# A change to a kernel

A Trainium2 kernel in Tile. Each change is traced through the code before it is run; then its result is given, and at the end why.

## The inputs

The reference program's inputs, by name, type and shape:

~~~text
L0_attn_hidden_states: float32 [8, 256, 128]
L0_attn_Wq: float32 [256, 128]
L0_attn_Wk: float32 [256, 128]
L0_attn_Wv: float32 [1024, 128]
L0_attn_Wo: float32 [128, 1024]
L0_attn_g_weight: float32 [64]
L0_ffn_gate_w: float32 [2, 128]
L0_ffn_w1: float32 [2, 128, 512]
L0_ffn_b1: float32 [2, 512]
L0_ffn_w2: float32 [2, 512, 128]
L0_ffn_b2: float32 [2, 128]
L0_ffn_sw1: float32 [128, 512]
L0_ffn_sb1: float32 [512]
L0_ffn_sw2: float32 [512, 128]
L0_ffn_sb2: float32 [128]
L1_attn_W_qkv: float32 [128, 384]
L1_attn_W_o: float32 [128, 128]
L1_ffn_Wg: float32 [8, 128]
L1_ffn_W1: float32 [8, 256, 128]
L1_ffn_W2: float32 [8, 256, 128]
L1_ffn_W3: float32 [8, 128, 256]
~~~

## The kernel

This version passes the check below. Parts that the changes do not touch are left out, as marked.

~~~python
import math
from contextlib import ExitStack
import numpy as np
import concourse.bass as bass
import concourse.tile as tile
from concourse import mybir
from concourse.masks import make_identity
from concourse._compat import with_exitstack
F32 = mybir.dt.float32
BF16 = mybir.dt.bfloat16
I32 = mybir.dt.int32
AF = mybir.ActivationFunctionType
ALU = mybir.AluOpType
AX = mybir.AxisListType
P = 128
B, T, D = 8, 256, 128
NT = B * T // P
TG = 4
NG = NT // TG
GW = TG * P
NH = 16
FD = 16
HD = 64
DH = 8
HID = 512
E, F = 8, 256
NFC = E * F // P
SN = 2 * TG + E - 1
SW = D + 2
SC = 3 * P
NEG = -1e30
LN_EPS = 1e-5
RMS_EPS = 1e-5
HEADS = [8 * f + 2 * i + j for f in range(2) for j in range(2) for i in range(4)]
# ... lines 35 to 83 left out
):
    nc = tc.nc
    early = ExitStack()
    dram = ctx.enter_context(tc.tile_pool(name="dram", bufs=1, space=bass.MemoryType.DRAM))
    cpool = ctx.enter_context(tc.tile_pool(name="const", bufs=1))
    xpool = ctx.enter_context(tc.tile_pool(name="x", bufs=6))
    gpool = ctx.enter_context(tc.tile_pool(name="group", bufs=2))
    hpool = ctx.enter_context(tc.tile_pool(name="hidden", bufs=4))
    spool = ctx.enter_context(tc.tile_pool(name="stat", bufs=4))
    first = ExitStack()
    w0pool = first.enter_context(tc.tile_pool(name="first", bufs=1, side="right"))
    layer0 = ExitStack()
    wpool = layer0.enter_context(tc.tile_pool(name="work", bufs=3))
    lpool = layer0.enter_context(tc.tile_pool(name="layer0", bufs=2))
    ps_a = early.enter_context(tc.tile_pool(name="ps_a", bufs=2, space=bass.MemoryType.PSUM))
    ps_m = early.enter_context(tc.tile_pool(name="ps_m", bufs=2, space=bass.MemoryType.PSUM))
    def m_bank(name):
        return ps_m.tile([P, 512], F32, tag="m", name=name)
    turns = [m_bank, m_bank]
    def bank(name):
        f = turns.pop(0)
        turns.append(f)
        return f(name)
    def load(src, cols, name, eng, pool=cpool):
        t = pool.tile([src.shape[0], cols], F32, tag=name, name=name, bufs=1)
        eng.dma_start(t, src)
        return t
    def load_x(g):
        t = xpool.tile([P, TG, D], F32, tag="x", name=f"x0_{g}")
        nc.sync.dma_start(
            t, x[g * GW : (g + 1) * GW, :].rearrange("(t p) d -> p t d", p=P)
        )
        return t
    def load_xt(g):
        t = lpool.tile([P, GW], F32, tag="xt", name=f"xt_{g}", bufs=NG)
        nc.sync.dma_start(t, xt[:, g * GW : (g + 1) * GW])
        return t
# ... lines 121 to 125 left out
    wo_raw = hpool.tile([P, 8 * D], F32, tag="hid", name="wo_raw")
# ... lines 127 to 137 left out
    ident = cpool.tile([P, P], F32, tag="ident", name="ident")
    make_identity(nc, ident)
    ident_bf = cpool.tile([P, P], BF16, tag="ident_bf", name="ident_bf")
    nc.vector.tensor_copy(ident_bf, ident)
    def blocks(name, inside, outside, lower):
        t = wpool.tile([P, SC], F32, tag="at", name=name)
# ... lines 144 to 155 left out
    causal = lpool.tile([P, 2 * P], F32, tag="causal", name="causal", bufs=1)
# ... lines 157 to 160 left out
    mask = cpool.tile([P, 4 * P], BF16, tag="mask", name="mask")
    for j in range(4):
        nc.vector.tensor_copy(mask[:, j * P : (j + 1) * P], neg[:, 0:P])
    before = cpool.tile([P, P], BF16, tag="before", name="before")
# ... lines 165 to 174 left out
    ones_bf = cpool.tile([P, P], BF16, tag="ones_bf", name="ones_bf")
    nc.gpsimd.memset(ones_bf, 1.0)
    slots = [
        dram.tile([SN * P, SW], F32, tag=f"slots{g}", name=f"slots{g}") for g in range(NG)
    ]
    answers = [
        dram.tile([2 * GW, D], F32, tag=f"answers{g}", name=f"answers{g}") for g in range(NG)
    ]
    empty = cpool.tile([P, SW], F32, tag="empty", name="empty")
    nc.gpsimd.memset(empty, 0.0)
    nc.gpsimd.memset(empty[:, D + 1 : D + 2], 1e6)
    for t in slots:
        nc.sync.dma_start(
            t.rearrange("(t p) w -> p t w", p=P),
            empty.unsqueeze(1).broadcast_to([P, SN, SW]),
        )
    def column(name, value):
        t = cpool.tile([P, 1], F32, tag=name, name=name)
        nc.gpsimd.memset(t, value)
        return t
# ... lines 195 to 197 left out
    wo_sb = lpool.tile([P, 8, D], F32, tag="wo", name="wo_sb", bufs=1)
# ... lines 199 to 201 left out
    ones3 = cpool.tile([3, 1], F32, tag="ones3", name="ones3")
    nc.gpsimd.memset(ones3, 1.0)
    b2col = cpool.tile([P, 1], F32, tag="b2col", name="b2col")
    gcol = cpool.tile([P, 1], F32, tag="gcol", name="gcol")
    gdiff = cpool.tile([P, P], F32, tag="gdiff", name="gdiff")
    def network_constants():
        pb = bank("pb")
        nc.tensor.matmul(pb[:, 0:1], b2_sb, ones3, start=True, stop=True)
        nc.vector.tensor_copy(b2col, pb[:, 0:1])
        nc.vector.tensor_sub(gcol, sml[:, S_GW : S_GW + 1], sml[:, S_GW + 1 : S_GW + 2])
        nc.vector.tensor_copy(gdiff, gcol.broadcast_to([P, P]))
    def transposed(src, name, eng, pbank=None, dst=None):
        pt = (pbank or bank)(f"pt_{name}")
        for t in range(TG):
            nc.tensor.transpose(pt[:, t * P : (t + 1) * P], src[:, t, :], ident)
        if dst is None:
            dst = gpool.tile([P, GW], F32, tag="xT", name=f"xT_{name}")
        if eng is nc.scalar:
            nc.scalar.copy(dst, pt)
        else:
            nc.vector.tensor_copy(dst, pt)
        return dst
    def layernorm(r, name, y=None):
        return scaled_rows(r, name, spreads(r, name), y)
    def spreads(r, name):
        n = r.shape[1]
        mv = spool.tile([P, n, 2], F32, tag="mv", name=f"mv_{name}")
        for t in range(n):
            st = spool.tile([P, 6], F32, tag="bn", name=f"bn_{name}_{t}")
            nc.vector.bn_stats(st, r[:, t, :])
            nc.vector.bn_aggr(mv[:, t, :], st)
        sd = spool.tile([P, n], F32, tag="sd", name=f"sd_{name}")
        nc.scalar.activation(sd, mv[:, :, 1], AF.Sqrt, bias=eps_ln)
        rs = spool.tile([P, n], F32, tag="rs", name=f"rs_{name}")
        nc.vector.reciprocal(rs, sd)
        return mv, rs
    def scaled_rows(r, name, spread, y=None):
        mv, rs = spread
        n = r.shape[1]
        if y is None:
            y = xpool.tile([P, n, D], F32, tag="x", name=f"x_{name}")
        for t in range(n):
            nc.vector.tensor_scalar(
                y[:, t, :],
                r[:, t, :],
                mv[:, t, 0:1],
                rs[:, t : t + 1],
                ALU.subtract,
                ALU.mult,
            )
        return y
    SQ_SCALE = 0.25 * math.sqrt(0.5)
    def attention0():
        two = cst[:, C_TWO : C_TWO + 32]
        sel = cst[:, C_SEL : C_SEL + P]
        xsum = spool.tile([P, B], F32, tag="xsum", name="xsum", bufs=1)
        vsum = spool.tile([P, 8, B], F32, tag="vsum", name="vsum", bufs=1)
        rsT = [
            lpool.tile([P, 512], F32, tag=f"rsT{i}", name=f"rsT{i}", bufs=1) for i in range(2)
# ... lines 261 to 264 left out
        def project(g):
            xT = xts[g]
            qTs[g] = lpool.tile([P, 2, GW], F32, tag="qT", name=f"qT_{g}")
            kTs[g] = gpool.tile([P, 4, GW], F32, tag="kT", name=f"kT_{g}")
            vs[g] = [
                hpool.tile([P, 2, NH * HD], F32, tag="hid", name=f"v_{g}_{s}") for s in range(2)
            ]
            def queries(f):
                pq = bank(f"pq_{g}_{f}")
                nc.tensor.matmul(
                    pq, wqk_sb[:, f * P : (f + 1) * P], xT, start=True, stop=True
                )
                nc.scalar.copy(qTs[g][:, f, :], pq)
            def keys(f):
                pk = bank(f"pk_{g}_{f}")
                nc.tensor.matmul(
                    pk, wqk_sb[:, (2 + f) * P : (3 + f) * P], xT, start=True, stop=True
                )
                for j in range(2):
                    nc.vector.tensor_scalar_mul(
                        kTs[g][:, 2 * f + j, :], pk, cst[:, C_M2 + j : C_M2 + j + 1]
                    )
            def values(t, hf):
                pv = bank(f"pv_{g}_{t}_{hf}")
                w = slice(hf * 512, (hf + 1) * 512)
                nc.tensor.matmul(
                    pv, xT[:, t * P : (t + 1) * P], wv_sb[:, w], start=True, stop=True
                )
                nc.scalar.copy(vs[g][t // 2][:, t % 2, w], pv)
# ... lines 294 to 318 left out
        def scores(n):
# ... lines 320 to 322 left out
            ps = ps_q.tile([P, 4, 512], F32, tag="q", name=f"s_{n}")
# ... lines 324 to 340 left out
            at = wpool.tile([P, 4, SC], F32, tag="at", name=f"at_{n}")
# ... lines 342 to 351 left out
        def attend0(n):
            b, s = n // 4, n % 4
            at, v = ats.pop(n), vs[b // 2][b % 2]
            py = ps_a.tile([P, 2, 2, P], F32, tag="a", name=f"py_{n}")
# ... lines 356 to 377 left out
            y = lpool.tile([P, 2, 2, P], F32, tag="y", name=f"y_{n}", bufs=11)
# ... lines 379 to 384 left out
            y2 = lpool.tile([P, 512], F32, tag="y2", name=f"y2_{n}", bufs=4)
# ... lines 386 to 388 left out
        def norms(b):
# ... lines 390 to 394 left out
            st = lpool.tile([P, 512], F32, tag="st", name=f"st_{b}", bufs=1)
            nc.vector.transpose(st, pm)
            sd = spool.tile([P, 16, 2], F32, tag="sdr", name=f"sdr_{b}")
# ... lines 398 to 406 left out
            rs = lpool.tile([P, 512], F32, tag="rs", name=f"rs_{b}", bufs=1)
            nc.vector.transpose(rs, rt)
            rs0[b] = rs
        def spread(b):
            rows = dram.tile([2, 4, 512], F32, tag="norms", name=f"nr_{b}", bufs=2)
            t = lpool.tile([P, 4, 512], F32, tag="bc", name=f"bc_{b}")
            for j in range(2):
                nc.sync.dma_start(rows[j], rs0[b][j:P:32, :])
            for j in range(2):
                nc.sync.dma_start(
                    t[j * HD : (j + 1) * HD], rows[j : j + 1].broadcast_to([HD, 4, 512])
                )
            for s in range(4):
                rs0[b, s] = t[:, s, :]
        def scaled(b, s):
            if b == B - 1:
                pb = bank(f"pbc_{b}{s}")
                r = slice(32 * s, 32 * s + 32)
                nc.tensor.matmul(pb, sel[r, :], rs0[b][r, :], start=True, stop=True)
            else:
                pb = rs0[b, s]
            yn = ys.pop(4 * b + s)
            nc.vector.tensor_mul(yn, yn, pb)
            ys[b, s] = yn.rearrange("p (c t) -> p c t", c=2)
        def outputs(b, q):
# ... lines 432 to 443 left out
            if t == 0:
                rs0["r", g] = gpool.tile([P, TG, D], F32, tag="r", name=f"r0_{g}")
# ... lines 446 to 449 left out
        def drain():
            t = [hpool.tile([P, 4, GW], F32, tag="hid", name=f"f0_{i}") for i in range(2)]
# ... lines 452 to 454 left out
            def buf(name, _):
                if name in at:
                    return at[name]
                used["hq"] += 1
                return ring[used["hq"] % 4]
            def pbank(_):
                if not ps:
                    ps.append(ps_q.tile([P, 4, 512], F32, tag="q", name="pf0"))
                used["ps"] += 1
                return ps[0][:, used["ps"] % 3, :]
# ... lines 465 to 509 left out
    def ffn0(g, buf, pbank, obank, even):
        got, hq = {}, {}
        def turn():
            got["x"] = transposed(xs[g], f"f{g}", nc.scalar)
        def split():
            pd = bank(f"pd_{g}")
            nc.tensor.matmul(pd, gdiff, got["x"], start=True, stop=True)
            got[0] = buf("x0T", g)
            nc.vector.scalar_tensor_tensor(
                got[0], pd, 0.0, got["x"], ALU.is_ge, ALU.mult
            )
            got[1] = buf("x1T", g)
            nc.gpsimd.tensor_sub(got[1], got["x"], got[0])
# ... lines 523 to 538 left out
        def down(n):
            k = (8 + n) % 12
            if n == 0:
                got["o"] = obank(f"pf_{g}")
            nc.tensor.matmul(
                got["o"],
                w2_sb[:, k * P : (k + 1) * P],
                hq.pop(n),
                start=(n == 0),
                stop=(n == 11),
            )
        def back():
            got["y"] = buf("hq", f"{g}_y")
            nc.scalar.activation(got["y"], got["o"], AF.Identity, bias=b2col)
        def ended():
            pt = pbank(f"pb_{g}")
            for t in range(TG):
                w = slice(t * P, (t + 1) * P)
                nc.tensor.transpose(pt[:, w], got["y"][:, w], ident)
            r = got["r"] = gpool.tile([P, TG, D], F32, tag="r", name=f"r1_{g}")
            nc.vector.tensor_add(r, pt.rearrange("p (t d) -> p t d", t=TG), xs[g])
            got["s"] = spreads(r, f"f{g}")
        def normed():
            xs[g] = scaled_rows(got["r"], f"f{g}", got["s"])
# ... lines 563 to 566 left out
    def in_line(lists):
        out = lists[0][:4]
        for i, pieces in enumerate(lists):
            body, ends = pieces[4:-2], pieces[-2:]
            if i + 1 < len(lists):
                after = lists[i + 1]
                body = body[:-4] + after[0:1] + body[-4:] + after[1:3]
                ends = ends[:1] + after[3:4] + ends[1:]
            out += body + ends
        return out
    def mid(name, g):
        return midpool.tile(
            [P, GW], F32, tag=name, name=f"{name}_{g}", bufs=3 if name == "hq" else 1
        )
    def o_bank(name):
        return ps_o.tile([P, 512], F32, tag="o", name=name)
    def a_bank(name):
        return ps_a.tile([P, 2, T], F32, tag="a", name=name).rearrange("p a t -> p (a t)")
    def q_bank(name):
        return ps_q.tile([P, 2, 512], F32, tag="q", name=name)[:, 0, :]
    def mid_done():
        nonlocal mpool
        mid_pools.close()
        first.close()
        mpool = ctx.enter_context(tc.tile_pool(name="layer2", bufs=2, side="right", reuse_waits="tile"))
        turns.append(o_bank)
    slot, later = [0], None
    def second_half():
        fixed, queue = {}, []
        def at(s, *piece):
            fixed.setdefault(s, []).append(piece)
# ... lines 598 to 601 left out
        maxima = [
            lpool.tile([P, 2, P], F32, tag=f"mx{i}", name=f"mx{i}", bufs=1) for i in range(2)
# ... lines 604 to 607 left out
        for i in range(2):
            t = lpool.tile([P, TG, NH, 32], F32, tag=f"vaug{i}", name=f"vaug{i}", bufs=1)
# ... lines 610 to 612 left out
        def pairs(name):
            return [
                ps_q.tile([P, 2, 512], F32, tag="q", name=f"{name}_{h}") for h in range(2)
            ]
        def inputs(g):
            rot = {}
            def turn():
                rot["x"] = transposed(xs[g], f"b{g}", nc.scalar)
                qT = lpool.tile([P, 2, GW], F32, tag="rq", name=f"rq_{g}")
                kT = gpool.tile([P, 4, GW], F32, tag="kT", name=f"kr_{g}")
                state[g] = qT, kT, vaug[g % 2]
            def rotated(n, part):
# ... lines 625 to 629 left out
                t = lpool.tile([P, 2, T], F32, tag="part", name=f"part_{g}_{n}{part}")
# ... lines 631 to 639 left out
                if part == 1:
                    full = lpool.tile([P, GW], F32, tag="rk", name=f"rk_{g}_{n}", bufs=1)
# ... lines 642 to 646 left out
                qT, kT, _ = state[g]
                if n == 0:
                    for j, rows_kept in enumerate((high, low)):
                        nc.scalar.activation(qT[:, j, :], rot[0], AF.Copy, scale=rows_kept)
                else:
                    for j in range(4):
                        nc.scalar.activation(
                            kT[:, j, :],
                            rot[1],
                            AF.Identity,
                            scale=cst[:, C_M4 + j : C_M4 + j + 1],
                            bias=cst[:, C_ONE + j : C_ONE + j + 1],
                        )
            def values():
                pv = bank(f"pw_{g}")
                for t in range(TG):
                    nc.tensor.matmul(
                        pv[:, t * P : (t + 1) * P],
                        rot["x"][:, t * P : (t + 1) * P],
                        wqkv_sb[:, 2 * P : 3 * P],
                        start=True,
                        stop=True,
                    )
                nc.scalar.copy(
                    vaug[g % 2][:, :, :, 0:DH].rearrange("p t h d -> p (t h) d"),
                    pv.rearrange("p (n d) -> p n d", d=DH),
                )
            s = 12 * g - 12
            at(s, turn)
            for n in range(2):
                at(s + 1 + 2 * n, rotated, 1 - n, 0)
                at(s + 1 + 2 * n, rotated, 1 - n, 1)
                at(s + 2 + 2 * n, masked, 1 - n)
            at(s + 6, values)
        def largest(b, part):
            qT, kT, _ = state[b // 2]
            c = (b % 2) * T
            ps = pairs(f"sa_{b}{part}")
            js = slice(0, 4) if part == 0 else slice(2 * part - 2, 2 * part)
            n_low = (3, 2, 1)[part]
            q = slice(c, c + P) if part == 0 else slice(c + P, c + T)
            k = slice(c, c + P) if part == 0 else slice(c, c + T)
            for i, r in enumerate(rows):
                o = ps[i // 2][:, i % 2, :]
                nc.tensor.matmul(
                    o.rearrange("p (j k) -> p j k", j=js.stop - js.start)[:, :n_low, :],
                    qT[r, 0, q],
                    kT[r, js.start : js.start + n_low, k],
                    start=True,
                    stop=False,
                )
            for i, r in enumerate(rows):
                if part == 1:
                    break
                o = ps[i // 2][:, i % 2, :]
                nc.tensor.matmul(
                    o.rearrange("p (j k) -> p j k", j=js.stop - js.start)[:, n_low, :],
                    qT[r, 1, q],
                    kT[r, 3, k],
                    start=False,
                    stop=False,
                )
            for i in range(4):
                o = ps[i // 2][:, i % 2, :]
                if part == 0:
                    nc.tensor.matmul(o, ident_bf, mask, start=False, stop=True)
                else:
                    nc.tensor.matmul(
                        o.rearrange("p (j k) -> p j k", j=2)[:, :, P : 2 * P],
                        ident_bf,
                        mask[:, 0 : 2 * P].rearrange("p (j k) -> p j k", j=2),
                        start=False,
                        stop=True,
                    )
            mx = maxima[b % 2][:, min(part, 1), :].rearrange("p (i r) -> p i r", r=32)
            for h in range(2):
                nc.vector.tensor_reduce(
                    mx[:, 2 * h : 2 * h + 2, 3 * js.start : 3 * js.stop - 2 : 3],
                    ps[h].rearrange("p i (j k) -> p i j k", j=js.stop - js.start),
                    AX.X,
                    ALU.max,
                    negate=True,
                )
        def turn_maxima(b):
            pt = bank(f"pmx_{b}")
            for q in range(2):
                nc.tensor.transpose(pt[:, q * P : (q + 1) * P], maxima[b % 2][:, q, :], ident)
            qT, c = state[b // 2][0], (b % 2) * T
            qms[b] = lpool.tile([P, 2, T], F32, tag="qm", name=f"qm_{b}")
            for j, rows_free in enumerate((low, high)):
                nc.vector.scalar_tensor_tensor(
                    qms[b][:, j, :],
                    pt[:, :T],
                    rows_free,
                    qT[:, j, c : c + T],
                    ALU.mult,
                    ALU.add,
                )
        def weights(b, part):
            kT = state[b // 2][1]
            c = (b % 2) * T
            ps = pairs(f"sb_{b}{part}")
            n = 2 if part < 2 else 4
            k = slice(c, c + P) if part < 2 else slice(c + P, c + T)
            q = slice(0, T) if part < 2 else slice(P, T)
            wd = T if part < 2 else P
            for jj in range(n):
                j = jj + (2 * part if part < 2 else 0)
                for i, r in enumerate(rows):
                    nc.tensor.matmul(
                        ps[i // 2][:, i % 2, jj * wd : (jj + 1) * wd],
                        kT[r, j, k],
                        qms[b][r, j // 3, q],
                        start=True,
                        stop=True,
                    )
            pr = hpool.tile([P, 4, 512], F32, tag="hid", name=f"pr_{b}{part}")
            for h in range(2):
                w = pr[:, 2 * h : 2 * h + 2, :]
                nc.scalar.activation(w, ps[h], AF.Exp)
                d = w.rearrange("p i (j q) -> p (i j) q", q=wd)[:, :, 0:P]
                last = nc.gpsimd.affine_select(
                    out=d,
                    in_=d,
                    compare_op=ALU.is_ge,
                    fill=0.0,
                    base=0,
                    pattern=[[0, 2 * n], [1, P]],
                    channel_multiplier=-1,
                )
            prs[b, part] = pr
            return last
        def attend1(b, j):
            va = state[b // 2][2]
            t, jp, jj = 2 * (b % 2), j // 2, j % 2
            if jj == 0:
                pas[b] = ps_a.tile([P, 2, T], F32, tag="a", name=f"pa_{b}{jp}")
            pa = pas[b]
            for m in range(2):
                for i, r in enumerate(rows):
                    nc.tensor.matmul(
                        pa[r, jj, :] if m == 0 else pa[r, jj, P:T],
                        va[:, t + m, 4 * i + j, :],
                        prs[b, jp][:, i, jj * T : (jj + 1) * T]
                        if m == 0
                        else prs[b, 2][:, i, j * P : (j + 1) * P],
                        start=(m == 0),
                        stop=(m == 1),
                    )
            if j == 0:
                ysb[b] = lpool.tile([P, 4, T], F32, tag="ya", name=f"ya_{b}", bufs=1)
            if jj == 1:
                nc.scalar.copy(ysb[b][:, 2 * jp : 2 * jp + 2, :], pa)
        def turned(b, q):
            pt = bank(f"pyt_{b}{q}")
            for j in range(4):
                nc.tensor.transpose(
                    pt[:, j * P : (j + 1) * P], ysb[b][:, j, q * P : (q + 1) * P], ident
                )
            heads = pt.rearrange("p (n r) -> p n r", r=32)
            den = spool.tile([P, NH, 1], F32, tag="den", name=f"den_{b}{q}")
            nc.vector.reciprocal(den, heads[:, :, DH : DH + 1])
            if q == 0:
                aug[b] = lpool.tile([P, 2, D], F32, tag="y1", name=f"y1_{b}")
            nc.vector.tensor_mul(
                aug[b][:, q, :].rearrange("p (n d) -> p n d", d=DH),
                heads[:, :, 0:DH],
                den.broadcast_to([P, NH, DH]),
            )
        def back1(b):
            y = aug.pop(b)
            pt = bank(f"pyu_{b}")
            for q in range(2):
                nc.tensor.transpose(pt[:, q * P : (q + 1) * P], y[:, q, :], ident)
            yTs[b] = lpool.tile([P, T], F32, tag="y1T", name=f"y1T_{b}")
            nc.scalar.copy(yTs[b], pt[:, :T])
        def ended1(b):
            g, s = b // 2, b % 2
            yT = yTs.pop(b)
            po = bank(f"pz_{b}")
            for q in range(2):
                nc.tensor.matmul(
                    po[:, q * P : (q + 1) * P],
                    yT[:, q * P : (q + 1) * P],
                    wo1_sb,
                    start=True,
                    stop=True,
                )
            if s == 0:
                rs[g] = gpool.tile([P, TG, D], F32, tag="r", name=f"r2_{g}")
            nc.vector.tensor_add(
                rs[g][:, 2 * s : 2 * s + 2, :],
                po[:, : 2 * P].rearrange("p (q d) -> p q d", q=2),
                xs[g][:, 2 * s : 2 * s + 2, :],
            )
            if s == 1:
                at(6 * (b + 2) + 4, normed1, g, spreads(rs[g], f"b{g}"))
        def normed1(g, spread):
            pay = [
                route.tile([P, TG, SW], F32, tag=f"pay{r}", name=f"pay{g}{r}") for r in range(2)
            ]
            xs[g] = scaled_rows(rs[g], f"b{g}", spread, pay[0][:, :, 0:D])
            nc.scalar.copy(pay[1][:, :, 0:D], xs[g])
            routed(g, pay, 12 * g + 22)
        nets, slot_is = {}, {}
        def routed(g, pay, s):
            turn, scores, chances, count, places = gates(g, xs[g], pay)
            def placed():
                slot_is[g], nets[g] = places()
            late = g == NG - 1
            for i, piece in zip((1, 2, 3, 4, 5) if late else (2, 3, 4, 5, 7), (turn, scores, count, placed, chances)):
                at(s + i, piece)
            for t in range(TG):
                at(s + (6 + t // 2 if late else 8 + t), sent, g, pay, t)
            at(s + (9 if late else 12), begun, g)
        def sent(g, pay, t):
            for r in range(2):
                i = nc.gpsimd.indirect_dma_start(
                    out=slots[g],
                    out_offset=bass.IndirectOffsetOnAxis(
                        ap=slot_is[g][:, t, r : r + 1], axis=0
                    ),
                    in_=pay[r][:, t, :],
                    in_offset=None,
                )
                apart(i, f"slots{g}")
        def begun(g):
            pieces = networks(g, nets[g])
            i = max(len(queue) - 8, 0)
            queue[i:i] = pieces[:2]
            queue.extend(pieces[2:] if i else [(None,)] * 4 + pieces[2:])
        for g in range(NG):
            inputs(g)
        for b in range(B):
            at(6 * (b + 1) + 5, turned, b, 0)
            at(6 * (b + 1) + 5, turned, b, 1)
            at(6 * (b + 2) + 2, back1, b)
            at(6 * (b + 2) + 3, ended1, b)
        queue += in_line(
            [ffn0(g, mid, bank, o_bank, lambda _: slot[0] % 2 == 0) for g in range(1, NG)]
        )
        s = -14
        while s < 6 * B or fixed or queue:
            slot[0] = s
            b, k = s // 6, s % 6
            if s == FREE:
                mid_done()
            if s == LATE:
                turns.extend([a_bank, q_bank, q_bank])
            if 0 <= b < B:
                if k == 0:
                    turn_maxima(b)
            if k % 2 == 0 and 0 <= b + 1 < B:
                largest(b + 1, k // 2)
            if k % 2 == 1 and 0 <= b < B:
                weights(b, k // 2)
            for f, *a in fixed.pop(s, ()):
                f(*a)
            n, left = 0, len(queue)
            if s < FREE and left:
                ends = [i for i, f in enumerate(queue) if f[0].__name__ == "normed"]
                n = -(-(ends[0] + 1) // (12 * (NG - len(ends)) - 13 - s))
            elif s < LATE:
                n = 2 - s % 2
            elif s < LAST:
                n = -(-left // (LAST - s))
            else:
                n = 6
            for _ in range(min(n, len(queue))):
                f, *a = queue.pop(0)
                if f is not None:
                    f(*a)
            if 1 <= k <= 4 and 0 <= b - 1 < B:
                attend1(b - 1, k - 1)
            s += 1
    def gates(g, x3, pay):
        got = {}
        def turn():
            dst = route.tile([P, GW], F32, tag="gT", name=f"gT_{g}", bufs=1)
            got["xT"] = transposed(x3, f"g{g}", nc.scalar, dst=dst)
        def scores():
            pg = bank(f"pe_{g}")
            for t in range(TG):
                nc.tensor.matmul(
                    pg[:, E * t : E * (t + 1)],
                    got["xT"][:, t * P : (t + 1) * P],
                    sml[:, S_WG : S_WG + E],
                    start=True,
                    stop=True,
                )
            got["ranks"] = ranks(g, pg)
        def count():
            got["counts"] = counts(g, got["ranks"][2])
        return (
            turn,
            scores,
            lambda: chances(g, *got["ranks"], pay),
            count,
            lambda: places(g, got["counts"], got["ranks"][3]),
        )
    def ranks(g, pg):
        s = spool.tile([P, TG, E], F32, tag="gs", name=f"gs_{g}")
        nc.vector.tensor_copy(s.rearrange("p t e -> p (t e)"), pg[:, : E * TG])
        shape = [P, TG, E, E]
        other = s.unsqueeze(2).broadcast_to(shape)
        own = s.unsqueeze(3).broadcast_to(shape)
        gt = spool.tile(shape, F32, tag="gt", name=f"gt_{g}", bufs=1)
        nc.vector.tensor_tensor(gt, other, own, ALU.is_gt)
        ge = spool.tile(shape, F32, tag="ge", name=f"ge_{g}", bufs=1)
        nc.vector.tensor_tensor(ge, other, own, ALU.is_ge)
        ge_f = ge.rearrange("p t a b -> p t (a b)")
        nc.vector.tensor_mul(
            ge_f,
            ge_f,
            cst[:, C_TRI : C_TRI + E * E].unsqueeze(1).broadcast_to([P, TG, E * E]),
        )
        nc.vector.tensor_max(gt, gt, ge)
        rank = spool.tile([P, TG, E], F32, tag="rank", name=f"rank_{g}")
        nc.vector.tensor_reduce(rank, gt, AX.X, ALU.add)
        chosen = route.tile([P, TG + 1, E], BF16, tag="chosen", name=f"chosen_{g}")
        nc.gpsimd.memset(chosen[:, TG, :], 0.0)
        nc.vector.tensor_single_scalar(chosen[:, 0:TG, :], rank, 2.0, op=ALU.is_lt)
        ranked = route.tile([P, TG, 2, E], F32, tag="ranked", name=f"ranked_{g}")
        for n in range(2):
            nc.vector.tensor_single_scalar(ranked[:, :, n, :], rank, float(n), op=ALU.is_equal)
        return s, rank, chosen, ranked
    def chances(g, s, rank, chosen, ranked, pay):
        top = spool.tile([P, TG, 1], F32, tag="top", name=f"top_{g}")
        nc.vector.tensor_reduce(top, s, AX.X, ALU.max)
        nc.vector.tensor_sub(s, s, top.broadcast_to([P, TG, E]))
        ex = spool.tile([P, TG, E], F32, tag="ex", name=f"ex_{g}")
        nc.scalar.activation(ex, s, AF.Exp)
        num = spool.tile([P, TG, E], F32, tag="num", name=f"num_{g}")
        nc.vector.scalar_tensor_tensor(num, rank, 2.0, ex, ALU.is_lt, ALU.mult)
        den = spool.tile([P, TG, 1], F32, tag="gden", name=f"gden_{g}")
        nc.vector.tensor_reduce(den, num, AX.X, ALU.add)
        rec = spool.tile([P, TG, 1], F32, tag="grec", name=f"grec_{g}")
        nc.vector.reciprocal(rec, den)
        gt = spool.tile([P, TG, E], F32, tag="gate", name=f"gate_{g}")
        nc.vector.tensor_mul(gt, num, rec.broadcast_to([P, TG, E]))
        w = spool.tile([P, TG, 2, E], F32, tag="gw", name=f"gw_{g}")
        nc.vector.tensor_mul(w, ranked, gt.unsqueeze(2).broadcast_to([P, TG, 2, E]))
        for n in range(2):
            nc.vector.tensor_reduce(pay[n][:, :, D : D + 1], w[:, :, n, :], AX.X, ALU.add)
            nc.vector.tensor_copy(
                pay[n][:, :, D + 1], cst[:, C_DEST + n : C_DEST + 2 * TG : 2]
            )
    def counts(g, chosen):
        n = TG
        pc = bank(f"pc1_{g}")
        pcv = pc[:, : E * (n + 1)].rearrange("p (t e) -> p t e", e=E)
        nc.tensor.matmul(
            pc[:, : E * (n + 1)],
            before,
            chosen.rearrange("p t e -> p (t e)"),
            start=True,
            stop=False,
        )
        for t in range(n):
            nc.tensor.matmul(
                pcv[:, t + 1 :, :],
                ones_bf,
                chosen[:, t : t + 1, :].broadcast_to([P, n - t, E]),
                start=False,
                stop=(t == n - 1),
            )
        return pcv
    def places(g, pcv, ranked):
        n = TG
        cnt = spool.tile([P, n + 1, E], F32, tag="cnt", name=f"cnt_{g}", bufs=1)
        nc.vector.tensor_copy(cnt, pcv)
        q = spool.tile([P, E, n], F32, tag="cq", name=f"cq_{g}", bufs=1)
        nc.vector.tensor_tensor(
            q,
            cnt[:, n, :].unsqueeze(2).broadcast_to([P, E, n]),
            cst[:, C_FULL : C_FULL + n].unsqueeze(1).broadcast_to([P, E, n]),
            ALU.is_gt,
        )
        tiles = spool.tile([P, E], F32, tag="tiles", name=f"tiles_{g}", bufs=1)
        nc.vector.tensor_reduce(tiles, q, AX.X, ALU.add)
        w = spool.tile([P, E, E], F32, tag="cw", name=f"cw_{g}", bufs=1)
        nc.vector.tensor_tensor(
            w,
            tiles.unsqueeze(1).broadcast_to([P, E, E]),
            cst[:, C_TRI : C_TRI + E * E].rearrange("p (a b) -> p a b", a=E),
            ALU.mult,
        )
        base = spool.tile([P, E], F32, tag="base", name=f"base_{g}", bufs=1)
        nc.vector.tensor_reduce(base, w, AX.X, ALU.add)
        place = spool.tile([P, n, E], F32, tag="place", name=f"place_{g}", bufs=1)
        nc.vector.scalar_tensor_tensor(
            place,
            base.unsqueeze(1).broadcast_to([P, n, E]),
            float(P),
            cnt[:, 0:n, :],
            ALU.mult,
            ALU.add,
        )
        pick2 = spool.tile([P, n, 2, E], F32, tag="pick2", name=f"pick2_{g}", bufs=1)
        nc.vector.tensor_tensor(
            pick2, ranked, place.unsqueeze(2).broadcast_to([P, n, 2, E]), ALU.mult
        )
        slot = spool.tile([P, n, 2], F32, tag="slot", name=f"slot_{g}", bufs=1)
        nc.vector.tensor_reduce(slot, pick2, AX.X, ALU.add)
        slot_i = spool.tile([P, n, 2], I32, tag="slot_i", name=f"slot_i_{g}", bufs=2)
        nc.vector.tensor_copy(slot_i, slot)
        nc.vector.tensor_add(base, base, tiles)
        u = spool.tile([P, SN, E], F32, tag="cu", name=f"cu_{g}", bufs=1)
        nc.vector.tensor_tensor(
            u,
            base.unsqueeze(1).broadcast_to([P, SN, E]),
            cst[:, C_TILE : C_TILE + SN].unsqueeze(2).broadcast_to([P, SN, E]),
            ALU.is_le,
        )
        nets = spool.tile([P, SN], F32, tag="nets", name=f"nets_{g}", bufs=1)
        nc.vector.tensor_reduce(nets, u, AX.X, ALU.add)
        nets_i = spool.tile([P, SN], I32, tag="nets_i", name=f"nets_i_{g}", bufs=3)
        nc.vector.tensor_scalar_min(nets_i, nets, float(E - 1))
        return slot_i, nets_i
    def apart(i, group):
        tc.declare_no_dep(i.ins, group=group, reason="each row is written once")
        tc.add_to_no_dep_group(group, i.ins)
    def networks(g, nets_i):
        xg, xT, h, hT, di, gs, net = {}, {}, {}, {}, {}, {}, {}
        n_chunks = -(-SN // TG)
        n_pairs = -(-SN // 2)
        def fetch(c):
            k = min(TG, SN - c * TG)
            xg[c] = mpool.tile([P, TG, SW], F32, tag="xg", name=f"xg_{g}{c}", bufs=3)
            nc.sync.dma_start(
                xg[c][:, :k, :],
                slots[g][c * GW : c * GW + k * P, :].rearrange("(t p) w -> p t w", p=P),
            )
        def turn_in(c):
            k = min(TG, SN - c * TG)
            pt = bank(f"px_{g}{c}")
            for t in range(k):
                nc.tensor.transpose(pt[:, t * P : (t + 1) * P], xg[c][:, t, 0:D], ident)
            xT[c] = mpool.tile([P, GW], F32, tag="xTs", name=f"xTs_{g}{c}")
            if slot[0] % 2 == 0 and slot[0] < LATE:
                nc.scalar.copy(xT[c][:, : k * P], pt[:, : k * P])
            else:
                nc.vector.tensor_copy(xT[c][:, : k * P], pt[:, : k * P])
            gs[c] = spool.tile([P, TG], F32, tag="gs4", name=f"gs4_{g}{c}")
            nc.gpsimd.tensor_copy(gs[c][:, :k], xg[c][:, :k, D])
            di[c] = spool.tile([P, TG], I32, tag="di", name=f"di_{g}{c}")
            nc.gpsimd.tensor_copy(di[c][:, :k], xg[c][:, :k, D + 1])
            if c + 2 < n_chunks:
                fetch(c + 2)
        def up(i):
            net[i] = nc.values_load(
                nets_i[0:1, i : i + 1],
                engines=[mybir.EngineType.PE],
                min_val=0,
                max_val=E - 1,
                skip_runtime_bounds_check_because="a count of at most 8, and no more than 7",
            )
            ph = bank(f"pg_{g}{i}")
            nc.tensor.matmul(
                ph,
                xT[i // TG][:, (i % TG) * P : (i % TG + 1) * P],
                e12_sb[:, bass.ds(net[i], 1), :].rearrange("p e f -> p (e f)"),
                start=True,
                stop=True,
            )
            h[i] = mpool.tile([P, F], F32, tag="hg", name=f"hg_{g}{i}", bufs=4)
            sl = mpool.tile([P, F], F32, tag="sl", name=f"sg_{g}{i}")
            if slot[0] < LATE:
                nc.scalar.activation(sl, ph[:, 0:F], AF.Tanh, scale=0.5)
                nc.vector.scalar_tensor_tensor(sl, sl, 1.0, ph[:, 0:F], ALU.add, ALU.mult)
                nc.vector.scalar_tensor_tensor(
                    h[i], sl, 0.5, ph[:, F : 2 * F], ALU.mult, ALU.mult
                )
            else:
                nc.scalar.activation(sl, ph[:, 0:F], AF.Silu)
                nc.vector.tensor_mul(h[i], ph[:, F : 2 * F], sl)
        def turn(m):
            k = min(2, SN - 2 * m)
            pt = bank(f"pt_{g}{m}")
            for a in range(k):
                for c in range(2):
                    w = slice((2 * a + c) * P, (2 * a + c + 1) * P)
                    nc.tensor.transpose(pt[:, w], h[2 * m + a][:, c * P : (c + 1) * P], ident)
            hT[m] = mpool.tile([P, 4, P], F32, tag="hT", name=f"hT_{g}{m}")
            nc.scalar.copy(
                hT[m][:, : 2 * k].rearrange("p a q -> p (a q)"), pt[:, : 2 * k * P]
            )
        def down(m):
            k = min(2, SN - 2 * m)
            po = bank(f"pd1_{g}{m}")
            yg = mpool.tile([P, 2, D], F32, tag="yg", name=f"yg_{g}{m}", bufs=3)
            for a in range(k):
                i = 2 * m + a
                for c in range(2):
                    nc.tensor.matmul(
                        po[:, a * P : (a + 1) * P],
                        hT[m][:, 2 * a + c, :],
                        e3_sb[:, bass.ds(net[i], 1), c * D : (c + 1) * D].rearrange(
                            "p e d -> p (e d)"
                        ),
                        start=(c == 0),
                        stop=(c == 1),
                    )
            for a in range(k):
                i = 2 * m + a
                c, t = i // TG, i % TG
                gt = gs[c][:, t : t + 1]
                if a == 0 and slot[0] >= LATE:
                    nc.vector.tensor_scalar_mul(yg[:, a, :], po[:, a * P : (a + 1) * P], gt)
                else:
                    nc.scalar.activation(
                        yg[:, a, :], po[:, a * P : (a + 1) * P], AF.Copy, scale=gt
                    )
                j = nc.gpsimd.indirect_dma_start(
                    out=answers[g],
                    out_offset=bass.IndirectOffsetOnAxis(ap=di[c][:, t : t + 1], axis=0),
                    in_=yg[:, a, :],
                    in_offset=None,
                    bounds_check=2 * GW - 1,
                    oob_is_err=False,
                )
                apart(j, f"answers{g}")
            if m == n_pairs - 1:
                joined(g)
        out = [(fetch, 0), (fetch, 1), (turn_in, 0)]
        for m in range(n_pairs + 2):
            for i in (2 * m, 2 * m + 1):
                if i < SN:
                    out.append((up, i))
                if i == 2 * m and m % 2 == 0 and m // 2 + 1 < n_chunks:
                    out.append((turn_in, m // 2 + 1))
            if 0 <= m - 1 < n_pairs:
                out.append((turn, m - 1))
            if m - 2 >= 0:
                out.append((down, m - 2))
        return out
    def joined(g):
        got = {}
        def fetched():
            y = got["y"] = mpool.tile([P, TG, 2, D], F32, tag="yb", name=f"yb_{g}")
            a = answers[g].rearrange("(t p r) d -> p t r d", t=TG, r=2)
            if g < NG - 1:
                nc.sync.dma_start(y, a)
            else:
                for t in range(TG):
                    nc.sync.dma_start(y[:, t], a[:, t])
        def added(ts):
            r, y = got["y"][:, ts, 0, :], got["y"][:, ts, 1, :]
            nc.vector.tensor_add(r, r, y)
            nc.vector.tensor_add(r, r, xs[g][:, ts, :])
        def spread(ts):
            got["s", ts.start] = spreads(got["y"][:, ts, 0, :], f"o{g}{ts.start}")
        def stored(ts):
            y = scaled_rows(
                got["y"][:, ts, 0, :], f"o{g}", got["s", ts.start], got["y"][:, ts, 1, :]
            )
            nc.sync.dma_start(
                out[g * GW + ts.start * P : g * GW + ts.stop * P, :].rearrange(
                    "(t p) d -> p t d", p=P
                ),
                y,
            )
        s = slot[0] + 3 - slot[0] % 2
        later(s, fetched)
        if g < NG - 1:
            for i, f in enumerate((added, spread, stored)):
                later(s + (2 + 2 * i if s < LATE else 1 + i), f, slice(0, TG))
        else:
            for h in range(2):
                for f in (added, spread, stored):
                    later(s + 1, f, slice(2 * h, 2 * h + 2))
    with (
        layer0,
        tc.tile_pool(name="ps_q", bufs=1, space=bass.MemoryType.PSUM) as ps_q,
        tc.manual_schedule(engines={mybir.EngineType.PE}),
    ):
        attention0()
    early.close()
    mid_pools = ExitStack()
    route = ctx.enter_context(tc.tile_pool(name="route", bufs=3, reuse_waits="tile"))
    e12_sb = load(e12, 2 * E * F, "e12", nc.sync, route).rearrange("p (e f) -> p e f", e=E)
    e3_sb = load(e3, E * F, "e3", nc.sync, route).rearrange("p (e d) -> p e d", e=E)
    lpool = ctx.enter_context(tc.tile_pool(name="layer1", bufs=2, reuse_waits="tile"))
    midpool = mid_pools.enter_context(tc.tile_pool(name="mid", bufs=1, side="right", reuse_waits="tile"))
    ps_q = ctx.enter_context(tc.tile_pool(name="ps_q", bufs=2, space=bass.MemoryType.PSUM, reuse_waits="tile"))
    ps_a = ctx.enter_context(tc.tile_pool(name="ps_a", bufs=1, space=bass.MemoryType.PSUM, reuse_waits="tile"))
    ps_m = ctx.enter_context(tc.tile_pool(name="ps_m", bufs=2, space=bass.MemoryType.PSUM, reuse_waits="tile"))
    ps_o = ctx.enter_context(tc.tile_pool(name="ps_o", bufs=1, space=bass.MemoryType.PSUM, reuse_waits="tile"))
    mpool = None
    FREE, LATE, LAST = 24, 6 * (B + 1), 6 * (B + 1) + 14
    with tc.manual_schedule(engines={mybir.EngineType.PE}):
        second_half()
_ORDER = [
    "x",
    "xt",
    "wqk",
    "wv",
    "wo",
    "small",
    "b2",
    "w1",
    "w2",
    "wqkv",
    "wsw",
    "wo1",
    "e12",
    "e3",
    "consts",
]
def laid_out(i):
    def chunks(w, n):
        return w.reshape(n, P, -1).transpose(1, 0, 2).reshape(P, -1)
    order = np.array(
        [128 * n + 32 * a + 8 * ((j - 1) % 4) + d for n in range(2) for a in range(4) for j in range(4) for d in range(DH)]
    )
    w1 = np.concatenate([i["L0_ffn_w1"], i["L0_ffn_sw1"][None]])
    w2 = np.concatenate([i["L0_ffn_w2"], i["L0_ffn_sw2"][None]])
    b1 = np.concatenate([i["L0_ffn_b1"], i["L0_ffn_sb1"][None]])
    qkv = i["L1_attn_W_qkv"]
    return {
        "x": i["L0_attn_hidden_states"].reshape(B * T, D),
        "wqk": np.concatenate([i["L0_attn_Wq"].T, i["L0_attn_Wk"].T], 1),
        "xt": i["L0_attn_hidden_states"].reshape(B * T, D).T,
        "wv": i["L0_attn_Wv"].reshape(NH, HD, D)[HEADS].reshape(NH * HD, D).T,
        "wo": chunks(i["L0_attn_Wo"].T.reshape(NH, HD, D)[HEADS].reshape(NH * HD, D), 8),
        "small": np.concatenate(
            [
                i["L0_ffn_gate_w"].T,
                i["L1_ffn_Wg"].T,
                b1.reshape(12, P).T,
                np.tile(i["L0_attn_g_weight"], 2)[:, None],
            ],
            1,
        ),
        "b2": np.concatenate([i["L0_ffn_b2"], i["L0_ffn_sb2"][None]]),
        "w1": w1.transpose(1, 0, 2).reshape(P, -1),
        "w2": chunks(w2.reshape(12 * P, D), 12),
        "wqkv": np.concatenate([qkv[:, order], qkv[:, 2 * D :]], 1),
        "wsw": qkv[:, order].reshape(D, 2 * NH, 2, DH // 2)[:, :, ::-1].reshape(D, 2 * D),
        "wo1": i["L1_attn_W_o"].reshape(4, 4, DH, D).transpose(1, 0, 2, 3).reshape(D, D),
        "e12": np.concatenate([i["L1_ffn_W1"], i["L1_ffn_W2"]], 1).reshape(2 * E * F, D).T,
        "e3": chunks(i["L1_ffn_W3"].transpose(0, 2, 1).reshape(E * F, D), NFC),
        "consts": shape_constants(),
    }
def kernel(**inputs):
    import concourse.bacc as bacc
    from concourse.bass_utils import run_bass_kernel_spmd
    given = laid_out({k: np.asarray(v) for k, v in inputs.items()})
    nc = bacc.Bacc("TRN2", target_bir_lowering=False, num_devices=1)
    arrays, args = {}, []
    for name in _ORDER:
        a = np.ascontiguousarray(given[name])
        arrays[f"in_{name}"] = a
        args.append(
            nc.dram_tensor(
                f"in_{name}", a.shape, mybir.dt.from_np(a.dtype), kind="ExternalInput"
            ).ap()
        )
    args.append(nc.dram_tensor("out_0", (B * T, D), F32, kind="ExternalOutput").ap())
    with tile.TileContext(nc) as tc:
        network(tc, *args)
    r = run_bass_kernel_spmd(nc, [arrays], core_ids=[0])
    return r.results[0]["out_0"].reshape(B, T, D)
~~~

## The check

Each version is built for the chip and then run in the instruction-level simulator with its race detector on. The run must end, and the outputs must be finite and agree with the reference within bounds. A version can fail by a data race, a semaphore race, a deadlock, NaN or inf, wrong values, a read of memory that it has not written, or a refusal by the build. The simulator fills memory that was never written with NaN and refuses most reads of bytes that still belong to an earlier tile. Tile gives a tile its slot at its first write; tiles of one tag take their slots in the order in which the code first writes them, while other ready work may be reordered; a deadlock over slots is found when the kernel is built. The race detector takes semaphore waits and drains, with what follows from them, as order. Queue order serves between TensorE's matmuls and transposes, except in the row-tile case below; on another engine it does not order a compute instruction's write after an earlier compute instruction's read, whatever the distance. It also counts as data races, when nothing orders them, two engines on one PSUM bank and 32-partition quadrant, reads included; two matmuls from different row tiles of one tiling mode into one bank and quadrant; and two Pool instructions in which different Q7 cores both read or both write the same 16 partitions, the cores being counted from each operand's start partition. A wait on an engine's compute instruction covers its earlier compute instructions. Most reads of SBUF or PSUM bytes last written under another tensor's name are refused, padding included.

## Change 1, to the kernel above

~~~diff
--- before.py
+++ after.py
@@ -1010,11 +1010,11 @@
                 start=False,
                 stop=(t == n - 1),
             )
-        return pcv
-    def places(g, pcv, ranked):
-        n = TG
         cnt = spool.tile([P, n + 1, E], F32, tag="cnt", name=f"cnt_{g}", bufs=1)
         nc.vector.tensor_copy(cnt, pcv)
+        return cnt
+    def places(g, cnt, ranked):
+        n = TG
         q = spool.tile([P, E, n], F32, tag="cq", name=f"cq_{g}", bufs=1)
         nc.vector.tensor_tensor(
             q,
@@ -1234,7 +1234,9 @@
     ps_o = ctx.enter_context(tc.tile_pool(name="ps_o", bufs=1, space=bass.MemoryType.PSUM, reuse_waits="tile"))
     mpool = None
     FREE, LATE, LAST = 24, 6 * (B + 1), 6 * (B + 1) + 14
-    with tc.manual_schedule(engines={mybir.EngineType.PE}):
+    with tc.manual_schedule(
+        engines={mybir.EngineType.PE, mybir.EngineType.Activation, mybir.EngineType.DVE, mybir.EngineType.SP}
+    ):
         second_half()
 _ORDER = [
     "x",
~~~

### Trace

1. Hunks in order.
 - Hunk 1: the `cnt` allocation (spool tag "cnt", bufs=1, [128, 5, 8] F32) and its VectorE copy out of the bank `pc1_{g}` move from `places` to `counts`, which now returns `cnt`. `places` takes `cnt` as its parameter.
 - Hunk 2: the second `manual_schedule` covered only PE. It now covers PE, Activation, DVE and SP, so those queues follow code order through `second_half`. Pool stays free.

2. Are the moved names sound? `count()` stores `counts(...)` in `got["counts"]`, and the `places` lambda passes it on. `cnt` is written in full (40 columns) from `pcv` before `q` and `place` read it. VectorE may read PSUM, and the output is in SBUF. Local `n = TG` is kept in both functions. This closes.

3. Does "cnt" with one buffer overlap between groups? For g=0 the base is s=22: count at 26, placed at 27. For g=1: 38 and 39. For g=3 (late, base 58): count at 61, placed at 62. Each `cnt` is read before the next is written. The bank is also drained inside `counts`, before later `bank()` calls. Closed by `at(s + i, piece)`.

4. What does hunk 2 demand? Suppose a tile's first write comes earlier in the code than the last read of the tile whose slot it takes. With a free VectorE that read may be scheduled first. If both sit on one queue fixed in code order, neither can run. So ring tiles with late readers need checking.

5. "hid", 4 buffers: `pr_{b+1}0` at k=1 is the fourth live tile. `pr_{b+1}1` at k=3 takes the slot of `pr_b0`, last read by `attend1` j=1 at k=2. At k=5 the slot of `pr_b1` was read by k=4. Closed.

6. "r", 2 buffers: `r2_0` lives from s=15 to 22 and `r2_1` starts at 27. Only `r1_3` can come between, and its `normed` is due by s=23. Closed. "nets_i", 3 buffers: g=3 writes at 62 and takes the slot of g=0, whose last `up` must come earlier. This needs the queue count.

7. Queue count. SN=15, n_chunks=4, n_pairs=8. `networks` returns 3 initial pieces, 15 `up`, 3 further `turn_in`, 8 `turn` and 8 `down`: 37. The ffn0 queue is paced to end before FREE=24, and its list is partly left out; leftovers would only delay what follows. `begun(0)` runs at 22+12=34: 2 pieces, 4 None, 35 pieces, which is 41.
 - s=34..45: n alternates 2, 1, so 18 go and 23 remain.
 - s=46: `begun(1)` gives i=15, two pieces inserted and 35 appended: 60 in all, network 0's last `down` being the 25th.
 - s=46..53: 12 go, leaving 48, that `down` now 13th.
 - s=54: ceil(48/14)=4; s=55: ceil(44/13)=4; s=56: ceil(40/12)=4. It is now 1st.
 - s=57: ceil(36/11)=4, so `down(7)` of network 0 runs here and calls `joined(0)`.
 All `up` pieces of network 0 precede 62, so "nets_i" closes.

8. When does `joined(0)` read its inputs? slot is 57, so s = 57+3-1 = 59. `fetched` goes to 59. As 59 >= LATE=54, `added` goes to 60. It runs `nc.vector.tensor_add(r, r, xs[g][:, ts, :])` with g=0.

9. Where is `xs[0]`? `normed1` sets `xs[g] = scaled_rows(rs[g], ..., pay[0][:, :, 0:D])`, so it is a view of `pay00`, route tag "pay0", in a pool with bufs=3. `pay00`, `pay10` and `pay20` fill the three slots at s=22, 34 and 46. `pay30` is first written by `normed1(3)`: `ended1(7)` runs at 57 and places it at 6*9+4=58. That VectorE `tensor_scalar` needs the slot of `pay00`, whose last reader is the `added(0)` at 60.

10. Does something move that read forward? Both instructions are on VectorE, and hunk 2 fixes VectorE in code order: the write at 58 stands ahead of the read at 60. The write waits for release of `pay00`, and the release waits for an add queued behind the write. Before the change VectorE was free and the add could go first, since its inputs come from `down` pieces up to s=57 and the load. A cycle follows.

11. Is the margin thin? `added(0)` would have to stand before 58; a `down(7)` at slot 54 already gives 57 and then 58, appended after `normed1` if that is present, and the count puts it at 57. Leftover ffn pieces would only push it later.

12. Weighing: the `cnt` move is sound. The fixed VectorE order meets the three-slot "pay0" ring in a cycle on every schedule, which the build should find as a slot deadlock before any simulation.

Verdict before the run: it deadlocks (chance of passing: 5 in 100).

### Result

The version deadlocked.

~~~text
DeadlockException: Deadlock detected!
Tile xg_21_4660 (needed by I-4661, InstDMACopy from kernel.py::1076) is waiting for a slot of tag 'xg' of pool 'layer2' (bufs=3); all of that tag's slots are held by xg_12_4341, xg_13_4363, xg_20_4658.
Tile pay30_4365 (needed by I-4367, InstTensorScalarPtr from kernel.py::244) is waiting for a slot of tag 'pay0' of pool 'route' (bufs=3); all of that tag's slots are held by pay00_2771, pay10_3305, pay20_3849.
Tile gs4_20_4775 (needed by I-4776, InstTensorCopy from kernel.py::1091) is waiting for a slot of tag 'gs4' of pool 'stat' (bufs=4); all of that tag's slots are held by gs4_10_4337, gs4_11_4359, gs4_12_4422, gs4_13_4542.
Tile di_20_4777 (needed by I-4778, InstTensorCopy from kernel.py::1093) is waiting for a slot of tag 'di' of pool 'stat' (bufs=4); all of that tag's slots are held by di_10_4339, di_11_4361, di_12_4424, di_13_4544.
If the tiles on a line above must be live at the same time, raise bufs= for their tag or give some of them another tag.
  line 1308, in kernel: with tile.TileContext(nc) as tc:
~~~

## Trying a fix

Steps 9 and 10 found it: `pay30_4365` waits for tag 'pay0', whose bufs=3 slots `pay00_2771`, `pay10_3305` and `pay20_3849` hold, and I-4367 stands ahead of `added` for group 0. The 'xg', 'gs4' and 'di' lines name network work stalled behind it.

~~~diff
--- before.py
+++ after.py
@@ -844,5 +844,6 @@
         def normed1(g, spread):
             pay = [
-                route.tile([P, TG, SW], F32, tag=f"pay{r}", name=f"pay{g}{r}") for r in range(2)
+                route.tile([P, TG, SW], F32, tag=f"pay{r}", name=f"pay{g}{r}", bufs=4 - 2 * r)
+                for r in range(2)
             ]
             xs[g] = scaled_rows(rs[g], f"b{g}", spread, pay[0][:, :, 0:D])
~~~

Four groups get four `pay0` slots, so the write at 58 waits for no `added`. Tag "pay1" falls to two, leaving six slots in all: `pay21` at 46 follows group 0's `sent` calls at 30 to 33, and `pay31` at 58 follows group 1's at 42 to 45. Counting on, `yb_3` at 69 follows `stored(1)` at 68, and the xg, gs4 and di rings close. A hidden cycle or race after 58 remains the risk, but a small one. Chance of passing: 86 in 100.

The patched version passed the check.

The pass confirms that four "pay0" slots with two "pay1" slots build and run; on a chip the patched version was not run. The patch cures the fault for the check and keeps the whole change. It gives up one "pay1" slot, hence possible overlap between groups. Its 68 and 69 rest on two guesses about left-out lines: that `later` works as `at` does, and that the ffn0 queue is empty at 34. Neither the smaller "pay1" ring nor the `cnt` move was tested alone.

## Why change 1 failed

The slot rule printed in the check decides: a tile takes its slot at its first write, and tiles of one tag are first written in code order. A write that needs a slot therefore cannot stand, on a queue fixed in code order, ahead of the read that frees it. The passing kernel fixed only PE in `second_half`, so VectorE could run the add first.

On a chip. The build stops while the instructions are being ordered, so no program exists and nothing reaches a chip.

The trace in hindsight. The verdict was right. Steps 7 to 10 decided it: the queue counts 41, 23, 60, 48 and 36 recount correctly, as do slots 57, 58 and 60.

Step 11 is false where it says "`added(0)` would have to stand before 58". A `down(7)` at slot 54 or 55 registers `added` at 58 before `normed1(3)` is registered there at 57, so the add would run first within 58. The real margin is two slots, from 57 to 55. The outcome is unaffected.

The count leaned on left-out lines in two places: the ffn0 queue being empty at 34, and `later` acting like `at`. The result fits both.

To carry over. When a change adds an engine to a manual schedule, list each pool ring whose slot-taking write, or work that waits for that write, sits on a fixed queue and whose old tile's last use sits on that queue too, or waits for work behind it there. Follow views such as `xs[g]` into the tile, and check that this use, or the work it waits for on that queue, precedes the write, or the work that waits for the write, in code order, including order within one scheduling slot.
